# A change to a kernel

A Trainium2 kernel in raw Bass. Each change is traced through the code before it is run; then its result is given, and at the end why.

## The inputs

From the reference program:

~~~python
kernel_name = 'mk_early_fusion_embed_d1_tok_img256_r4_ea58ef'
~~~

The reference program's inputs, by name, type and shape:

~~~text
x: float32 [2, 64, 64, 64]
x_txt: int32 [2, 512]
fside_BS_continuous_positions: float32 [2, 512]
L0_tok_qkv_w: float32 [192, 64]
L0_tok_qkv_b: float32 [192]
L0_tok_proj_w: float32 [64, 64]
L0_tok_proj_b: float32 [64]
L0_txt_emb: float32 [64, 64]
L0_txt_locality_shapes: float32 [64, 4]
L0_txt_w1: float32 [128, 64, 7]
L0_txt_b1: float32 [128]
L0_txt_w2: float32 [64, 128, 5]
L0_txt_b2: float32 [64]
L0_txt_w3: float32 [1, 64, 3]
L0_txt_b3: float32 [1]
L0_txt_multiscale_widths: float32 [4]
L0_txt_scale_weights: float32 [4]
L0_attn_ln1_g: float32 [2, 64]
L0_attn_ln1_b: float32 [2, 64]
L0_attn_w_qkv: float32 [2, 64, 192]
L0_attn_w_out: float32 [2, 64, 64]
L0_attn_b_out: float32 [2, 64]
L0_attn_res_w: float32 [2, 8, 1, 33, 1]
L0_attn_ln2_g: float32 [2, 64]
L0_attn_ln2_b: float32 [2, 64]
L0_attn_w1: float32 [2, 64, 128]
L0_attn_b1: float32 [2, 128]
L0_attn_w2: float32 [2, 128, 64]
L0_attn_b2: float32 [2, 64]
L0_ffn_gate_w: float32 [64, 16]
L0_ffn_gate_b: float32 [16]
L0_ffn_w1: float32 [16, 64, 128]
L0_ffn_w2: float32 [16, 64, 128]
L0_ffn_w3: float32 [16, 128, 64]
~~~

## The kernel

This version passes the check below. Parts that the changes do not touch are left out, as marked.

~~~python
from contextlib import ExitStack
import numpy as np
import concourse.bass as bass
from concourse import mybir
F32 = mybir.dt.float32
I32 = mybir.dt.int32
ALU = mybir.AluOpType
ACT = mybir.ActivationFunctionType
AX = mybir.AxisListType
P = 128
B = 2
C = 64
NH = 8
HD = C // NH
IMG = 64
WIN = 8
NT_IMG = IMG * IMG // P
S_TXT = 512
NT = NT_IMG + S_TXT // P
N_TOK = NT * P
M = 64
GROUP = N_TOK // M
CHUNK = 512
NCH = N_TOK // CHUNK
# ... lines 25 to 30 stand in the diff
    def add(self, name, rows, array):
        array = np.asarray(array)
        self.at[name] = (rows, self.width, array.shape[1])
        self.parts.append((rows, self.width, array))
        self.width += array.shape[1]
    def array(self):
        out = np.zeros((P, self.width), np.float32)
        for (r0, r1), at, a in self.parts:
            out[r0:r1, at:at + a.shape[1]] = a
        return out
    def view(self, tile, name):
        (r0, r1), at, w = self.at[name]
        return tile[r0:r1, at:at + w]
def wait_alone(eng, sem, value, passed):
    eng.wait_ge(sem, value)
    eng.sem_inc(passed, 1)
class Steps:
    def __init__(self, eng, sem):
        self.eng, self.sem, self.base, self.n = eng, sem, 0, 0
# ... lines 50 to 52 left out
    def hold(self):
        self.eng.wait_ge(self.sem, self.base + self.n)
# ... lines 55 to 57 left out
    def leave(self, turns):
        assert self.n == self.per, (self.n, self.per)
        base, n = self.outer
        self.base, self.n = base, n + turns * self.per
def image_attention(nc, ctx, ps, x, wa, cols, h_img):
    NROW = IMG // WIN
    NW = NROW * WIN
    SCALE = float(HD) ** -0.5
    HP = NH // 2
    sb = lambda n, s: ctx.enter_context(nc.sbuf_tensor(n, s, F32))
    sem = lambda n: ctx.enter_context(nc.semaphore(n))
    x_in = sb("x_in", [P, 2, TPC, B, C])
    xT = sb("xT", [P, NROW, CHUNK])
    qT = sb("qT", [P, NROW, CHUNK])
    kT = sb("kT", [P, NROW, CHUNK])
    rope_a = sb("rope_a", [P, 2, CHUNK])
    rope_b = sb("rope_b", [P, 2, CHUNK])
    W = lambda n: cols.view(wa, n)
    ident = W("ident")
# ... lines 77 to 84 left out
    with nc.Block() as block:
        @block.sync
        def _(sp):
            with sp.Fori(0, NROW // 2) as i:
                for u in range(2):
                    sp.wait_ge(s_xu, 2 * i + u + 1)
                    for b in range(B):
                        rows = x[b].rearrange("(i u t y) x c -> i u (y x) t c", u=2, t=TPC, y=2)
                        sp.dma_start(x_in[:, u, :, b, :], rows[i, u]).then_inc(s_x[u], 16)
        @block.tensor
        def _(pe):
            pe.sem_inc(s_xu, 2)
            pe.sem_inc(s_ra, 4)
            with pe.Fori(0, NROW // 2) as i:
                for u in range(2):
# ... lines 100 to 105 left out
                    pe.sem_inc(s_xu, 1)
                    pe.wait_ge(s_xT, 2 * i + u + 1)
                    pe.wait_ge(s_ra, 4 * (2 * i + u) + 4)
                    chunk = xT[:, :, :].rearrange("p (i u) n -> p i u n", u=2)[:, i, u]
                    for n, name in enumerate(("wq", "wq_pair", "wk", "wk_pair")):
                        pe.matmul(ps[:, 1 + n, :], W(name), chunk, start=True, stop=True).then_inc(s_qk, 1)
        @block.scalar
        def _(act):
            with act.Fori(0, NROW // 2) as i:
                for u in range(2):
                    act.wait_ge(s_tr, 2 * i + u + 1)
                    out = xT[:, :, :].rearrange("p (i u) (w y x) -> p i u y w x", u=2, y=WIN, x=WIN)[:, i, u]
                    for y in range(WIN):
                        ins = act.activation(out[:, y], ps[:, 0, y * IMG:(y + 1) * IMG].rearrange(
                            "p (w x) -> p w x", x=WIN), ACT.Copy)
                    ins.then_inc(s_xT, 1)
        @block.vector
        def _(dve):
            dve.sem_inc(s_rd, 1)
            with dve.Fori(0, NROW // 2) as i:
                for u in range(2):
                    for n in range(4):
                        dve.wait_ge(s_qk, 4 * (2 * i + u) + n + 1)
                        if n == 0:
                            dve.wait_ge(s_rd, 2 * i + u + 1)
                        out = (rope_a, rope_b)[n % 2][:, n // 2, :].rearrange("p (w n) -> p w n", w=WIN)
                        dve.scalar_tensor_tensor(
                            out=out, in0=ps[:, 1 + n, :].rearrange("p (w n) -> p w n", w=WIN),
                            scalar=W("bias")[:, n:n + 1], in1=over_windows(("cos", "sin")[n % 2]),
                            op0=ALU.add, op1=ALU.mult).then_inc(s_ra, 1)
        @block.gpsimd
        def _(pool):
            with pool.Fori(0, NROW // 2) as i:
                for u in range(2):
                    pool.wait_ge(s_ra, 4 * (2 * i + u) + 8)
                    for n, dst in enumerate((qT, kT)):
# ... lines 142 to 162 stand in the diff
    s_mx = sem("window_max")
    s_sub = sem("window_sub")
    s_e = sem("window_exp")
    s_pt = sem("window_probsT")
    s_ptc = sem("window_probsT_copied")
    s_pv = sem("window_pv")
    s_iv = sem("window_inverse")
    s_at = sem("window_att")
    s_ot = sem("window_attT")
    s_otc = sem("window_attT_copied")
    s_pr = sem("window_projected")
# ... lines 174 to 226 stand in the diff
            dve.wait_ge(s_init, 1)
            for hp in range(2):
# ... lines 229 to 288 stand in the diff
                        p0 = b * C + y * WIN
                        sp.dma_start(dst[r, y], proj[p0:p0 + WIN, r]).then_inc(s_out, 16)
            sp.wait_ge(s_out, 16 * B * WIN * NROW)
def text_field(nc, ctx, ps, bytes_rep, positions_rep, wt, cols, hh):
    TT = S_TXT // P
    TILES = B * TT
    E = C + 4
    TWO_PI = 6.283185
    K1, K2, K3 = 7, 5, 3
    sb = lambda n, s, d=F32: ctx.enter_context(nc.sbuf_tensor(n, s, d))
    sem = lambda n: ctx.enter_context(nc.semaphore(n))
    W = lambda n: cols.view(wt, n)
    byte = sb("byte", [C, B, S_TXT], I32)
    pos = sb("pos", [P, B, S_TXT])
    onehot = sb("onehot", [C, B, S_TXT + K1 - 1])
    conv1 = sb("conv1", [P, B, S_TXT + K2 - 1])
    conv2 = sb("conv2", [C, B, S_TXT + K3 - 1])
# ... lines 306 to 315 left out
    turns = sb("turns", [P, 2, NS, S_TXT])
    env = sb("envelope", [P, TT, B, NS, S_TXT])
    wave = sb("wave", [P, TT, B, NS, S_TXT])
    packet = turns
# ... lines 320 to 332 left out
    s_a = sem("turns_shifted")
# ... lines 334 to 342 left out
    with nc.Block() as block:
        @block.sync
        def _(sp):
            sp.dma_start(byte[:, :, :], bytes_rep).then_inc(s_in, 16)
            sp.dma_start(pos[:, :, :], positions_rep).then_inc(s_in, 16)
        @block.vector
        def _(dve):
# ... lines 350 to 357 left out
            for half in range(2):
                dve.wait_ge(s_ga, half + 1)
# ... lines 360 to 395 left out
            wide = amp_scale[:].rearrange("p (t c) -> p t c", c=1).broadcast_to([P, TILES, C])
# ... lines 397 to 494 left out
    at = np.linspace(0.0, 1.0, S_TXT, dtype=np.float32).reshape(-1, P).T
# ... lines 496 to 501 left out
        sb = lambda n, s: ctx.enter_context(nc.sbuf_tensor(f"{name}_{n}", s, F32))
# ... lines 503 to 507 left out
        sem = lambda n: ctx.enter_context(nc.semaphore(f"{name}_{n}"))
# ... lines 509 to 552 left out
class Layer:
    HP = NH // 2
    V1 = HD + 1
    VP = 2 * HD + 1
    ITERS = 6
    U = 3
    def __init__(self, nc, ctx, ps, hh, weights, cols):
        self.nc, self.ctx, self.ps, self.hh = nc, ctx, ps, hh
        self.W = lambda n: cols.view(weights, n)
        self.y = self.sb("y", [P, NT, B, C])
        self.sems = {}
    def sb(self, n, s, ctx=None):
        return (ctx or self.ctx).enter_context(self.nc.sbuf_tensor(n, s, F32))
    def sem(self, name):
        if name not in self.sems:
            self.sems[name] = self.ctx.enter_context(self.nc.semaphore(name))
        return self.sems[name]
# ... lines 570 to 577 left out
    s_y = ctx.enter_context(nc.semaphore("y_ready"))
# ... lines 579 to 586 left out
    nc, ps, W, U = L.nc, L.ps, L.W, L.U
    sem = L.sem
    s_n, s_nu, s_t, s_xT, s_xu, s_v, s_vc = (sem("norm1_" + n) for n in (
        "ready", "used", "transposed", "xT_ready", "xT_copied", "values", "values_copied"))
    at = lambda i, u: NCH * turn + U * i + u
# ... lines 592 to 644 left out
def landmarks(L, turn, xnT, ql_diag, kl_diag, X, XT, Z, ZT):
    nc, ps, W, sem = L.nc, L.ps, L.W, L.sem
    G = B * NH
    SCALE = float(HD) ** -0.5
    s_s, s_pr, s_b, s_at, s_e, s_tr, s_tc, s_mx, s_ar, s_m2 = (sem("lm_" + n) for n in (
        "dve", "projected", "diag", "scores", "exp", "transposed", "copied", "max", "all_max", "inputs"))
# ... lines 651 to 655 left out
        mx = L.sb("lm_max", [M, G], stage)
# ... lines 657 to 659 left out
        inv = L.sb("lm_inv", [M, 1], stage)
# ... lines 661 to 717 left out
                wait_alone(pool, s_mx, 2 * turn + 2, L.sem("waits_passed"))
# ... lines 719 to 730 left out
                wait_alone(pe, s_b, turn + 1, L.sem("waits_passed"))
# ... lines 732 to 735 left out
                wait_alone(pe, s_mx, 2 * turn + 1, L.sem("waits_passed"))
# ... lines 737 to 740 left out
def pseudo_inverse(L, turn, X, XT, Z, ZT):
    nc, ps, W, sem = L.nc, L.ps, L.W, L.sem
    G = B * NH
    s_p = sem("pinv_product")
    s_c = sem("pinv_copied")
    with ExitStack() as stage:
        A = L.sb("XZ", [M, G, M], stage)
        T = L.sb("pinv_T", [M, 2, G, M], stage)
        eye = W("ident")[0:M, 0:M].rearrange("p (g n) -> p g n", g=1).broadcast_to([M, NH, M])
        at = lambda i, k: 4 * (L.ITERS * turn + i) + k
        half = lambda b: slice(b * NH, (b + 1) * NH)
        bank = lambda b: ps[0:M, b, :].rearrange("p (g n) -> p g n", n=M)
        with nc.Block() as block:
            @block.tensor
            def _(pe):
                with pe.Fori(0, L.ITERS) as i:
                    def product(k, lhsT, rhs, banks=0, last=True):
                        for g in range(G):
                            ins = pe.matmul(ps[0:M, banks + g // NH, g % NH * M:(g % NH + 1) * M], lhsT(g), rhs(g),
                                            start=True, stop=True)
                        if last:
                            ins.then_inc(s_p, 1)
                    wait_alone(pe, s_c, at(i, 0) + 1, L.sem("waits_passed"))
                    product(0, lambda g: XT[:, g], lambda g: Z[:, g])
                    wait_alone(pe, s_c, at(i, 1) + 1, L.sem("waits_passed"))
                    product(1, lambda g: A[:, g], lambda g: T[:, 0, g])
                    wait_alone(pe, s_c, at(i, 2) + 1, L.sem("waits_passed"))
                    product(2, lambda g: A[:, g], lambda g: T[:, 1, g])
                    wait_alone(pe, s_c, at(i, 3) + 1, L.sem("waits_passed"))
# ... lines 770 to 788 left out
def landmark_values(L, turn, xnT, V, ql_diag, O):
    nc, ps, W, sem = L.nc, L.ps, L.W, L.sem
    HP, VP, G = L.HP, L.VP, B * L.HP
    s_kp, s_kc, s_s, s_cm, s_nm, s_e, s_al, s_t, s_tc, s_td, s_pv, s_o, s_i = (sem("lv_" + n) for n in (
        "k_projected", "k_copied", "scores", "chunk_max", "new_max", "exp", "alpha", "transposed", "copied_act",
        "copied_dve", "pv", "summed", "init"))
    with ExitStack() as stage:
        kT = L.sb("lv_kT", [C, B, CHUNK], stage)
        pr = L.sb("lv_probs", [P, B, HP, CHUNK], stage)
        prT = L.sb("lv_probsT", [P, B, HP, TPC, P], stage)
        cm = L.sb("lv_chunk_max", [P, B, HP], stage)
        mx = L.sb("lv_max", [P, B, HP], stage)
# ... lines 801 to 804 left out
        with nc.Block() as block:
            @block.tensor
            def _(pe):
                with pe.Fori(0, NCH) as c:
                    for b in range(B):
                        wait_alone(pe, s_o, n(c, 0) + 1, L.sem("waits_passed"))
                        chunk = xnT[:, :].rearrange("p (c n) -> p c n", n=CHUNK)[:, c]
# ... lines 812 to 839 left out
                wait_alone(dve, s_i, (B * NCH + 1) * turn + 1, L.sem("waits_passed"))
# ... lines 841 to 871 left out
            def _(act):
                with act.Fori(0, NCH) as c:
# ... lines 874 to 876 left out
                    for b in range(B):
# ... lines 878 to 881 left out
                        act.activation(al[:, b], dl[:, b], ACT.Exp).then_inc(s_al, 1)
                    for b in range(B):
                        for p in range(HP):
                            act.wait_ge(s_t, HP * n(c, b) + p + 1)
                            if p % 2 == 0:
                                act.activation(prT[:, b, p], ps[:, 4 * b + p, :].rearrange(
                                    "p (t n) -> p t n", n=P), ACT.Copy).then_inc(s_tc, 1)
def landmark_weights(L, turn, O, ZT, w_diag):
    nc, ps, W, sem = L.nc, L.ps, L.W, L.sem
    HP, V1, G = L.HP, L.V1, B * L.HP
    s_i, s_o, s_p, s_d = (sem("lw_" + n) for n in ("init", "o_ready", "product", "diag"))
    with ExitStack() as stage:
        inv = L.sb("lw_inv", [P, G], stage)
        On = L.sb("lw_o", [P, G, HD], stage)
        O0 = L.sb("lw_o0", [M, 2, G, HD], stage)
        with nc.Block() as block:
            @block.vector
            def _(dve):
# ... lines 900 to 905 left out
                for q in range(2):
                    rows = slice(q * M, (q + 1) * M)
                    st.tick(dve.memset(w_diag[rows, :, :, q, HD:V1], 1.0))
                    wide = inv[rows].rearrange("p (g e) -> p g e", e=1).broadcast_to([M, G, HD])
# ... lines 910 to 921 left out
            def _(pe):
                wait_alone(pe, s_i, 8 * turn + 8, L.sem("waits_passed"))
                for q in range(2):
                    for g in range(G):
                        b, p = divmod(g, HP)
                        ins = pe.matmul(ps[0:M, q, g * HD:(g + 1) * HD], ZT[:, b * NH + 2 * p + q], O0[:, q, g],
                                        start=True, stop=True)
                ins.then_inc(s_p, 1)
def value_convolution(L, turn, V, res):
    nc, ps, W, sem = L.nc, L.ps, L.W, L.sem
# ... lines 932 to 934 left out
    before = W("band_before").rearrange("p (h n) -> p h n", h=NH)
    after = W("band_after").rearrange("p (h n) -> p h n", h=NH)
    with nc.Block() as block:
        @block.tensor
        def _(pe):
            for n in range(NU):
                h, b = divmod(n, B)
                p, q = divmod(h, 2)
                vals = V[:, :, b, p, q * HD:(q + 1) * HD]
                if n >= 8:
                    pe.wait_ge(s_cc, NU * turn + n - 7)
                out = ps[:, n % 8, 0:NT * HD].rearrange("p (t d) -> p t d", d=HD)
                pe.matmul(out, near[:, h], vals[:, 1:NT + 1], start=True, stop=False)
                pe.matmul(out, before[:, h], vals[:, 0:NT], start=False, stop=False)
                pe.matmul(out, after[:, h], vals[:, 2:NT + 2], start=False, stop=True).then_inc(s_c, 1)
        def copy(eng, fn, parity):
            for n in range(NU):
                h, b = divmod(n, B)
                eng.wait_ge(s_c, NU * turn + n + 1)
                fn(res[:, :, b, h * HD:(h + 1) * HD], ps[:, n % 8, 0:NT * HD].rearrange(
                    "p (t d) -> p t d", d=HD)).then_inc(s_cc, 1)
        @block.vector
        def _(dve):
            copy(dve, dve.tensor_copy, 0)
def attend(L, turn, xnT, kl_diag, w_diag, res, y):
    nc, ps, W, sem = L.nc, L.ps, L.W, L.sem
    HP, V1 = L.HP, L.V1
    s_qp, s_qc, s_s, s_mx, s_sub, s_e, s_t, s_tc, s_pv, s_iv, s_a, s_ar, s_ot, s_otc, s_pr, s_y, s_b = (
# ... lines 963 to 1047 stand in the diff
                with pool.Fori(0, NCH) as c:
                    rows = y[:, :, :, :].rearrange("p (c t) b e -> p c t b e", t=TPC)[:, c]
# ... lines 1050 to 1070 stand in the diff
        "ready", "transposed", "xT_ready", "hidden", "gelu", "out", "bias_added", "y"))
    at = lambda i, u: NCH * turn + U * i + u
    with ExitStack() as stage:
        xn = L.sb("ff_xn", [P, U, TPC, B, C], stage)
        xs = L.sb("ff_xs", [P, U, CHUNK], stage)
        hd = L.sb("ff_hidden", [P, U, B, CHUNK], stage)
        with nc.Block() as block:
            @block.gpsimd
            def _(pool):
                wide = W("b2").rearrange("p (t b c) -> p t b c", t=1, b=1).broadcast_to([P, TPC, B, C])
                with pool.Fori(0, NCH // U) as i:
                    for u in range(U):
                        pool.tensor_tensor(chunk_of(y, i, u), chunk_of(y, i, u), wide, ALU.add).then_inc(s_b, 1)
            @block.vector
            def _(dve):
                with dve.Fori(0, NCH // U) as i:
                    for u in range(U):
                        normed(dve, norm, xn[:, u], i, u).then_inc(s_n, 1)
                    for u in range(U):
                        dve.wait_ge(s_o, at(i, u) + 1)
                        dve.wait_ge(s_b, at(i, u) + 1)
                        dve.tensor_tensor(chunk_of(y, i, u), chunk_of(y, i, u), ps[:, 6 + u % 2, :].rearrange(
                            "p (t b c) -> p t b c", t=TPC, b=B), ALU.add).then_inc(s_y, 1)
            @block.tensor
            def _(pe):
                with pe.Fori(0, NCH // U) as i:
                    for u in range(U):
                        pe.wait_ge(s_n, at(i, u) + 1)
                        for t in range(TPC):
                            ins = pe.transpose(ps[:, u, t * P:(t + 1) * P],
                                               xn[:, u, t].rearrange("p b c -> p (b c)"), W("ident"))
                        ins.then_inc(s_t, 1)
                    for u in range(U):
                        pe.wait_ge(s_x, at(i, u) + 1)
                        for b in range(B):
                            k = B * u + b
                            bank = (3, 4, 5)[k % 3]
                            if k >= 3:
                                pe.wait_ge(s_g, B * at(i, 0) + k - 2)
                            pe.matmul(ps[:, bank, :], W(f"w1_{b}"), xs[:, u], start=True, stop=True).then_inc(s_h, 1)
                    for u in range(U):
                        pe.wait_ge(s_g, B * at(i, u) + B)
                        if u == 2:
                            pe.wait_ge(s_y, at(i, 0) + 1)
# ... lines 1115 to 1119 left out
                    pe.wait_ge(s_y, at(i, 0) + U)
            @block.scalar
            def _(act):
                with act.Fori(0, NCH // U) as i:
                    for u in range(U):
                        act.wait_ge(s_t, at(i, u) + 1)
                        act.activation(xs[:, u], ps[:, u, :], ACT.Identity, bias=W("ln2_b"),
                                       scale=W("ln2_g")).then_inc(s_x, 1)
                    for u in range(U):
                        for b in range(B):
                            k = B * u + b
                            act.wait_ge(s_h, B * at(i, 0) + k + 1)
                            act.activation(hd[:, u, b], ps[:, (3, 4, 5)[k % 3], :], ACT.Gelu,
                                           bias=W("b1")).then_inc(s_g, 1)
def attention_layer(L, turn, norm):
    y, HP = L.y, L.HP
    with ExitStack() as stage:
        norm.run(y, 1 + 2 * turn)
        xnT = L.sb("xnT", [P, N_TOK], stage)
        V_padded = L.sb("V", [P, NT + 2, B, HP, L.VP], stage)
        V = V_padded[:, 1:NT + 1]
        w_diag = L.sb("w_diag", [P, B, HP, 2, L.V1], stage)
        kl_diag = L.sb("kl_diag", [C, B, NH, M], stage)
        res = L.sb("res", [P, NT, B, C], stage)
        project_values(L, turn, norm, xnT, V, V_padded)
        with ExitStack() as inner:
            X, XT, Z, ZT = (L.sb(n, [M, B * NH, M], inner) for n in ("X", "XT", "Z", "ZT"))
# ... lines 1147 to 1156 left out
NE = 16
HID = 128
TOP = 2
def route(nc, ctx, ps, norm, xT, gate, W):
    U = Layer.U
    sem = lambda n: ctx.enter_context(nc.semaphore("route_" + n))
    s_n, s_nu, s_t, s_x, s_xu, s_l, s_lg = map(sem, ("ready", "used", "transposed", "xT_ready", "xT_copied",
                                                    "logits", "logits_copied"))
    s_d, s_e = sem("dve"), sem("exp")
    with ExitStack() as stage:
        sb = lambda n, s: stage.enter_context(nc.sbuf_tensor("rt_" + n, s, F32))
# ... lines 1168 to 1174 left out
        with nc.Block() as block:
            @block.vector
            def _(dve):
# ... lines 1178 to 1193 left out
                wide = lambda k: small[:, k].rearrange("p (n e) -> p n e", e=1).broadcast_to([P, NT * B, NE])
# ... lines 1195 to 1252 left out
def experts(nc, ctx, ps, xT, gate, w1, w2, w3, hh):
    sem = lambda n: ctx.enter_context(nc.semaphore("moe_" + n))
# ... lines 1255 to 1257 left out
    sb = lambda n, s: ctx.enter_context(nc.sbuf_tensor("moe_" + n, s, F32))
# ... lines 1259 to 1263 left out
    unit = lambda e, c, b: B * NCH * e + B * c + b
# ... lines 1265 to 1364 left out
    twice = lambda a: np.tile(np.asarray(a).reshape(-1, 1), (B, 1))
# ... lines 1366 to 1387 left out
    near, before, after = (banded(s).transpose(1, 0, 2) for s in (0, -P, P))
# ... lines 1389 to 1391 left out
def build(nc, x, bytes_rep, positions_rep, w_img, w_txt, w_att, w_moe, w1, w2, w3, h_img, out, cols):
    with ExitStack() as ctx:
        ps = ctx.enter_context(nc.psum_tensor("ps", [P, 8, 512], F32))
        hh = ctx.enter_context(nc.sbuf_tensor("hh", [P, NT, B, C], F32))
        sem = lambda n: ctx.enter_context(nc.semaphore(n))
# ... lines 1397 to 1435 left out
                        wait_alone(sp, s_l, 16 * turn + 16, L.sem("waits_passed"))
# ... lines 1437 to 1463 left out
    pair = np.arange(C) ^ 1
    wq, wk, wv = w[0:C], w[C:2 * C], w[2 * C:3 * C]
# ... lines 1466 to 1471 left out
    c.add("bias_v", all_rows, np.tile(bv, (P, B)))
    c.add("wproj", all_rows, both(i["L0_tok_proj_w"].T))
    c.add("bias_proj", all_rows, np.tile(i["L0_tok_proj_b"], (P, 2)))
    half = HD // 2
# ... lines 1476 to 1509 left out
~~~

## The check

Each version is built for the chip and then run in the instruction-level simulator with its race detector on. The run must end, and the outputs must be finite and agree with the reference within bounds. A version can fail by a data race, a semaphore race, a deadlock, NaN or inf, wrong values, a read of memory that it has not written, or a refusal by the build. The simulator fills memory that was never written with NaN and refuses most reads of bytes that still belong to an earlier tile. The race detector takes semaphore waits and drains, with what follows from them, as order. Queue order serves between TensorE's matmuls and transposes, except in the row-tile case below; on another engine it does not order a compute instruction's write after an earlier compute instruction's read, whatever the distance. It also counts as data races, when nothing orders them, two engines on one PSUM bank and 32-partition quadrant, reads included; two matmuls from different row tiles of one tiling mode into one bank and quadrant; and two Pool instructions in which different Q7 cores both read or both write the same 16 partitions, the cores being counted from each operand's start partition. A wait on an engine's compute instruction covers its earlier compute instructions. Most reads of SBUF or PSUM bytes last written under another tensor's name are refused, padding included.

## Change 1, to the kernel above

~~~diff
--- before.py
+++ after.py
@@ -25,6 +25,22 @@
 TPC = CHUNK // P
 NS = 4
 ROUND = 1.5 * 2.0 ** 23
+def pipelined(eng, n, stages):
+    deepest = max(lag for lag, _ in stages)
+    turns = (deepest + 1) // 2
+    def peeled(h):
+        for lag, emit in stages:
+            if 0 <= h - lag < n:
+                emit(*divmod(h - lag, 2))
+    for h in range(2 * turns):
+        peeled(h)
+    with eng.Fori(0, n // 2 - turns) as i:
+        for lane in range(2):
+            for lag, emit in stages:
+                back, k = divmod(lane - lag, 2)
+                emit(i + turns + back, k)
+    for h in range(n, n + deepest):
+        peeled(h)
 class Columns:
     def __init__(self):
         self.at, self.width, self.parts = {}, 0, []
@@ -142,21 +158,24 @@
                         out = dst[:, :, :].rearrange("p (i u) n -> p i u n", u=2)[:, i, u]
                         ins = pool.tensor_tensor(out, rope_a[:, n], rope_b[:, n], ALU.add)
                     ins.then_inc(s_rd, 1)
-    q_diag = sb("q_diag", [P, 2, B, C])
-    k_diag = sb("k_diag", [P, 2, NH, C])
-    x_twice = sb("x_twice", [P, 2, 2, C])
-    scores = sb("scores", [P, 2, NH * C])
-    probs = sb("probs", [P, 2, NH * C])
-    probsT = sb("probsT", [P, 2, NH * C])
+    q_diag = sb("q_diag", [P, 4, B, C])
+    k_diag = sb("k_diag", [P, 4, NH, C])
+    x_twice = sb("x_twice", [P, 4, 2, C])
+    scores = sb("scores", [P, 4, NH * C])
+    probs = sb("probs", [P, 4, NH * C])
+    probsT = sb("probsT", [P, 4, NH * C])
     V1 = HD + 1
-    v_diag = sb("v_diag", [P, 2, HP, B, 2, V1])
-    row_max = sb("row_max", [P, 2, NH])
-    row_inv = sb("row_inv", [P, 2, NH])
-    att = sb("att", [P, 2, NH, HD])
-    attT = sb("attT", [P, P])
+    v_diag = sb("v_diag", [P, 4, HP, B, 2, V1])
+    row_max = sb("row_max", [P, 4, NH])
+    row_inv = sb("row_inv", [P, 2, 2, NH])
+    att = sb("att", [P, 2, 2, NH, HD])
+    attT = sb("attT", [P, 2, P])
     proj = sb("proj", [P, NROW, WIN, C])
+    warm = sb("warm_exp", [P, 1])
     s_op = sem("window_operands")
+    s_xt = sem("window_x_twice")
     s_opu = sem("window_operands_used")
+    s_vu = sem("window_x_twice_used")
     s_s = sem("window_scores")
     s_v = sem("window_values")
     s_vd = sem("window_v_diag")
@@ -174,53 +193,72 @@
     s_prc = sem("window_projected_copied")
     s_init = sem("window_init")
     s_out = sem("h_img_stored")
-    nturn = NW // 2
-    unit = lambda i, u: 2 * i + u
+    turns = NW // 4
+    pair = lambda i, lane: 2 * i + lane
+    win = lambda i, lane, u: 4 * i + 2 * lane + u
+    def window(t, i, lane, u):
+        v = t[:, :, :].rearrange("p r (w n) -> p (r w) n", n=C).rearrange("p (i k) n -> p i k n", k=4)
+        return v[:, i, 2 * lane + u].rearrange("p (a n) -> p a n", a=1)
     with nc.Block() as block:
         @block.gpsimd
         def _(pool):
             batches = W("batch_of").rearrange("p (b n) -> p b n", n=1).broadcast_to([P, B, C])
             heads = W("head_of").rearrange("p (h n) -> p h n", n=1).broadcast_to([P, NH, C])
-            with pool.Fori(0, nturn) as i:
-                for u in range(2):
-                    win = lambda t: t[:, :, :].rearrange("p r (w n) -> p (r w) n", n=C).rearrange(
-                        "p (i u) n -> p i u n", u=2)[:, i, u]
-                    pool.wait_ge(s_opu, unit(i, u) + 1)
-                    pool.tensor_tensor(q_diag[:, u], win(qT).rearrange("p (a n) -> p a n", a=1).broadcast_to(
-                        [P, B, C]), batches, ALU.mult)
-                    pool.tensor_copy(x_twice[:, u], win(xT).rearrange("p (a n) -> p a n", a=1).broadcast_to([P, 2, C]))
-                    pool.tensor_tensor(k_diag[:, u], win(kT).rearrange("p (a n) -> p a n", a=1).broadcast_to(
-                        [P, NH, C]), heads, ALU.mult).then_inc(s_op, 1)
+            with pool.Fori(0, turns) as i:
+                for lane in range(2):
+                    for u in range(2):
+                        k = 2 * lane + u
+                        pool.wait_ge(s_opu, win(i, lane, u) + 1)
+                        pool.tensor_tensor(q_diag[:, k], window(qT, i, lane, u).broadcast_to([P, B, C]), batches,
+                                           ALU.mult)
+                        pool.tensor_tensor(k_diag[:, k], window(kT, i, lane, u).broadcast_to([P, NH, C]), heads,
+                                           ALU.mult).then_inc(s_op, 1)
         @block.tensor
         def _(pe):
-            pe.sem_inc(s_opu, 2)
+            pe.sem_inc(s_opu, 4)
+            pe.sem_inc(s_vu, 2)
+            pe.sem_inc(s_prc, 2)
             pe.wait_ge(s_init, 2)
-            with pe.Fori(0, nturn) as i:
+            def product(i, lane):
                 for u in range(2):
-                    pe.wait_ge(s_op, unit(i, u) + 1)
-                    pe.matmul(ps[:, u, :], q_diag[:, u].rearrange("p b n -> p (b n)"),
-                              k_diag[:, u].rearrange("p h n -> p (h n)"), start=True, stop=True).then_inc(s_s, 1)
-                    pe.matmul(ps[:, 2 + u, 0:P], x_twice[:, u].rearrange("p a n -> p (a n)"), W("wv"),
-                              start=True, stop=True).then_inc(s_v, 1)
+                    k = 2 * lane + u
+                    pe.wait_ge(s_op, win(i, lane, u) + 1)
+                    pe.matmul(ps[:, k, :], q_diag[:, k].rearrange("p b n -> p (b n)"),
+                              k_diag[:, k].rearrange("p h n -> p (h n)"), start=True, stop=True).then_inc(s_s, 1)
+            def values(i, lane):
+                pe.wait_ge(s_xt, win(i, lane, 0) + 2)
                 for u in range(2):
-                    pe.wait_ge(s_v, unit(i, u) + 1)
-                    pe.sem_inc(s_opu, 1)
-                    pe.wait_ge(s_e, unit(i, u) + 1)
+                    ins = pe.matmul(ps[:, 4 + lane, u * P:(u + 1) * P],
+                                    x_twice[:, 2 * lane + u].rearrange("p a n -> p (a n)"), W("wv"),
+                                    start=True, stop=True)
+                ins.then_inc(s_v, 1)
+            def transposes(i, lane):
+                for u in range(2):
+                    k = 2 * lane + u
+                    pe.wait_ge(s_e, win(i, lane, u) + 1)
                     for n in range(HP):
-                        ins = pe.transpose(ps[:, u, n * P:(n + 1) * P], probs[:, u, n * P:(n + 1) * P], ident)
+                        ins = pe.transpose(ps[:, k, n * P:(n + 1) * P], probs[:, k, n * P:(n + 1) * P], ident)
                     ins.then_inc(s_pt, 1)
+            def outputs(i, lane):
+                pe.wait_ge(s_vd, pair(i, lane) + 1)
+                pe.wait_ge(s_prc, pair(i, lane) + 1)
                 for u in range(2):
-                    pe.wait_ge(s_vd, unit(i, u) + 1)
-                    pe.wait_ge(s_ptc, unit(i, u) + 1)
+                    k = 2 * lane + u
+                    pe.wait_ge(s_ptc, win(i, lane, u) + 1)
                     for n in range(HP):
-                        ins = pe.matmul(ps[:, 4 + u, n * 4 * V1:(n + 1) * 4 * V1], probsT[:, u, n * P:(n + 1) * P],
-                                        v_diag[:, u, n].rearrange("p b h e -> p (b h e)"), start=True, stop=True)
-                    ins.then_inc(s_pv, 1)
-                pe.wait_ge(s_at, 2 * i + 2)
-                pe.transpose(ps[:, 6, 0:P], att[:, :].rearrange("p u h d -> p (u h d)"), ident).then_inc(s_ot, 1)
-                pe.wait_ge(s_otc, i + 1)
-                pe.matmul(ps[:, 7, 0:P], attT[:], W("wproj"), start=True, stop=True).then_inc(s_pr, 1)
-                pe.wait_ge(s_prc, i + 1)
+                        ins = pe.matmul(ps[:, 6 + lane, (u * HP + n) * 4 * V1:(u * HP + n + 1) * 4 * V1],
+                                        probsT[:, k, n * P:(n + 1) * P],
+                                        v_diag[:, k, n].rearrange("p b h e -> p (b h e)"), start=True, stop=True)
+                ins.then_inc(s_pv, 1)
+            def turned(i, lane):
+                pe.wait_ge(s_at, pair(i, lane) + 1)
+                pe.transpose(ps[:, 6 + lane, 3 * P:4 * P], att[:, lane].rearrange("p u h d -> p (u h d)"),
+                             ident).then_inc(s_ot, 1)
+            def projected(i, lane):
+                pe.wait_ge(s_otc, pair(i, lane) + 1)
+                pe.matmul(ps[:, 6 + lane, 0:P], attT[:, lane], W("wproj"), start=True, stop=True).then_inc(s_pr, 1)
+            pipelined(pe, 2 * turns, [(1, transposes), (0, product), (2, turned), (1, outputs), (0, values),
+                                      (2, projected)])
         @block.vector
         def _(dve):
             dve.memset(v_diag[:], 0.0).then_inc(s_init, 1)
@@ -229,60 +267,79 @@
                 ins = dve.memset(v_diag[hp * C:(hp + 1) * C, :, :, :, hp, HD:V1], 1.0)
             ins.then_inc(s_init, 1)
             dve.wait_ge(s_init, 2)
-            bias_v = W("bias_v").rearrange("p (b n e h d) -> p b n e h d", b=B, n=HP, e=1, h=2)
-            with dve.Fori(0, nturn) as i:
+            bias_v = W("bias_v").rearrange("p (b n h d) -> p b n h d", b=B, n=HP, h=2)
+            def softmax(i, lane):
+                s3 = lambda k: ps[:, k, :].rearrange("p (h n) -> p h n", h=NH)
                 for u in range(2):
-                    dve.wait_ge(s_s, unit(i, u) + 1)
-                    s3 = ps[:, u, :].rearrange("p (h n) -> p h n", h=NH)
-                    dve.tensor_reduce(row_max[:, u], s3, AX.X, ALU.max).then_inc(s_mx, 1)
+                    dve.wait_ge(s_s, win(i, lane, u) + 1)
+                    dve.sem_inc(s_opu, 1)
+                    k = 2 * lane + u
+                    dve.tensor_reduce(row_max[:, k], s3(k), AX.X, ALU.max).then_inc(s_mx, 1)
                 for u in range(2):
-                    dve.wait_ge(s_v, unit(i, u) + 1)
+                    dve.wait_ge(s_mx, win(i, lane, u) + 1)
+                    k = 2 * lane + u
+                    wide = row_max[:, k].rearrange("p (h n) -> p h n", n=1).broadcast_to([P, NH, C])
+                    dve.tensor_tensor(scores[:, k].rearrange("p (h n) -> p h n", h=NH), s3(k), wide,
+                                      ALU.subtract).then_inc(s_sub, 1)
+            def values(i, lane):
+                dve.wait_ge(s_v, pair(i, lane) + 1)
+                dve.sem_inc(s_vu, 1)
+                for u in range(2):
                     for hp in range(2):
                         rows = slice(hp * C, (hp + 1) * C)
-                        src = ps[rows, 2 + u, 0:P].rearrange("p (b n h d) -> p b n h d", b=B, n=HP, h=2)
-                        ins = dve.tensor_tensor(v_diag[rows, u, :, :, hp, 0:HD].rearrange("p n b d -> p b n d"),
-                                                src[:, :, :, hp], bias_v[rows, :, :, 0, hp], ALU.add)
-                    ins.then_inc(s_vd, 1)
-                for u in range(2):
-                    s3 = ps[:, u, :].rearrange("p (h n) -> p h n", h=NH)
-                    dve.wait_ge(s_mx, unit(i, u) + 1)
-                    mx = row_max[:, u].rearrange("p (h n) -> p h n", n=1).broadcast_to([P, NH, C])
-                    dve.tensor_tensor(scores[:, u].rearrange("p (h n) -> p h n", h=NH), s3, mx,
-                                      ALU.subtract).then_inc(s_sub, 1)
-                for u in range(2):
-                    dve.wait_ge(s_pv, unit(i, u) + 1)
-                    out = ps[:, 4 + u, 0:HP * 4 * V1].rearrange("p (n b h e) -> p n b h e", n=HP, b=B, h=2)
-                    for b in range(B):
-                        rows = slice(b * C, (b + 1) * C)
-                        ins = dve.reciprocal(row_inv[rows, u].rearrange("p (n h) -> p n h", h=2), out[rows, :, b, :, HD])
-                    ins.then_inc(s_iv, 1)
-                for u in range(2):
-                    dve.wait_ge(s_iv, unit(i, u) + 1)
-                    out = ps[:, 4 + u, 0:HP * 4 * V1].rearrange("p (n b h e) -> p n b h e", n=HP, b=B, h=2)
-                    for b in range(B):
-                        rows = slice(b * C, (b + 1) * C)
-                        inv = row_inv[rows, u].rearrange("p (n h e) -> p n h e", h=2, e=1).broadcast_to([C, HP, 2, HD])
-                        ins = dve.tensor_tensor(att[rows, u].rearrange("p (n h) d -> p n h d", h=2),
-                                                out[rows, :, b, :, 0:HD], inv, ALU.mult)
-                    ins.then_inc(s_at, 1)
-                dve.wait_ge(s_pr, i + 1)
-                dst = proj[:, :, :, :].rearrange("p r w c -> p (r w c)").rearrange("p (i n) -> p i n", n=2 * C)
-                dve.tensor_tensor(dst[:, i], ps[:, 7, 0:P], W("bias_proj"), ALU.add).then_inc(s_prc, 1)
+                        src = ps[rows, 4 + lane, u * P:(u + 1) * P].rearrange("p (b n h d) -> p b n h d", b=B, n=HP, h=2)
+                        ins = dve.tensor_tensor(
+                            v_diag[rows, 2 * lane + u, :, :, hp, 0:HD].rearrange("p n b d -> p b n d"),
+                            src[:, :, :, hp], bias_v[rows, :, :, hp], ALU.add)
+                ins.then_inc(s_vd, 1)
+            def normalise(i, lane):
+                dve.wait_ge(s_pv, pair(i, lane) + 1)
+                out = ps[:, 6 + lane, 0:2 * HP * 4 * V1].rearrange("p (n b h e) -> p n b h e", n=2 * HP, b=B, h=2)
+                for b in range(B):
+                    rows = slice(b * C, (b + 1) * C)
+                    ins = dve.reciprocal(row_inv[rows, lane].rearrange("p u (n h) -> p (u n) h", h=2),
+                                         out[rows, :, b, :, HD])
+                ins.then_inc(s_iv, 1)
+                dve.wait_ge(s_iv, pair(i, lane) + 1)
+                for b in range(B):
+                    rows = slice(b * C, (b + 1) * C)
+                    inv = row_inv[rows, lane].rearrange("p u (n h e) -> p (u n) h e", h=2, e=1)
+                    ins = dve.tensor_tensor(att[rows, lane].rearrange("p u (n h) d -> p (u n) h d", h=2),
+                                            out[rows, :, b, :, 0:HD], inv.broadcast_to([C, 2 * HP, 2, HD]), ALU.mult)
+                ins.then_inc(s_at, 1)
+            def projected(i, lane):
+                dve.wait_ge(s_pr, pair(i, lane) + 1)
+                dst = proj[:, :, :, :].rearrange("p r w c -> p (r w c)").rearrange("p (i k n) -> p i k n", k=2, n=2 * C)
+                dve.tensor_tensor(dst[:, i, lane], ps[:, 6 + lane, 0:P], W("bias_proj"), ALU.add).then_inc(s_prc, 1)
+            pipelined(dve, 2 * turns, [(0, softmax), (1, normalise), (0, values), (2, projected)])
         @block.scalar
         def _(act):
-            with act.Fori(0, nturn) as i:
+            act.activation(warm[:], ident[:, 0:1], ACT.Exp)
+            def twice(i, lane):
                 for u in range(2):
-                    act.wait_ge(s_sub, unit(i, u) + 1)
-                    act.activation(probs[:, u], scores[:, u], ACT.Exp, scale=SCALE).then_inc(s_e, 1)
+                    k = 2 * lane + u
+                    if u == 0:
+                        act.wait_ge(s_vu, pair(i, lane) + 1)
+                    act.activation(x_twice[:, k], window(xT, i, lane, u).broadcast_to([P, 2, C]),
+                                   ACT.Copy).then_inc(s_xt, 1)
+            def exponentials(i, lane):
                 for u in range(2):
-                    act.wait_ge(s_pt, unit(i, u) + 1)
-                    act.activation(probsT[:, u], ps[:, u, :], ACT.Copy).then_inc(s_ptc, 1)
-                act.wait_ge(s_ot, i + 1)
-                act.activation(attT[:], ps[:, 6, 0:P], ACT.Copy).then_inc(s_otc, 1)
+                    k = 2 * lane + u
+                    act.wait_ge(s_sub, win(i, lane, u) + 1)
+                    act.activation(probs[:, k], scores[:, k], ACT.Exp, scale=SCALE).then_inc(s_e, 1)
+            def probabilities(i, lane):
+                for u in range(2):
+                    k = 2 * lane + u
+                    act.wait_ge(s_pt, win(i, lane, u) + 1)
+                    act.activation(probsT[:, k], ps[:, k, :], ACT.Copy).then_inc(s_ptc, 1)
+            def turned(i, lane):
+                act.wait_ge(s_ot, pair(i, lane) + 1)
+                act.activation(attT[:, lane], ps[:, 6 + lane, 3 * P:4 * P], ACT.Copy).then_inc(s_otc, 1)
+            pipelined(act, 2 * turns, [(1, probabilities), (0, twice), (2, turned), (0, exponentials)])
         @block.sync
         def _(sp):
             with sp.Fori(0, NROW) as r:
-                sp.wait_ge(s_prc, (r + 1) * (WIN // 2))
+                sp.wait_ge(s_prc, (r + 1) * (WIN // 2) + 2)
                 for b in range(B):
                     dst = h_img[b].rearrange("(r y w x) c -> r y x w c", r=NROW, y=WIN, w=WIN)
                     for y in range(WIN):
@@ -963,85 +1020,86 @@
         sem("at_" + n) for n in ("q_projected", "q_copied", "scores", "max", "sub", "exp", "transposed", "copied",
                                  "pv", "inverse", "normalised", "with_res", "outT", "outT_copied", "projected", "y",
                                  "bias_added"))
-    H = TPC // 2
     with ExitStack() as stage:
-        qT = L.sb("at_qT", [C, B, CHUNK], stage)
+        qT = L.sb("at_qT", [C, 2, B, P], stage)
         sc = L.sb("at_scores", [P, 4, NH * M], stage)
         prT = L.sb("at_probsT", [P, 4, HP, P], stage)
         mx = L.sb("at_max", [P, 4, NH], stage)
         inv = L.sb("at_inv", [P, 2, B * NH], stage)
         o = L.sb("at_out", [P, 2, B, NH, HD], stage)
         oT = L.sb("at_outT", [P, 2, P], stage)
-        n = lambda c, half, k: 4 * H * (NCH * turn + c) + 4 * half + k
-        m = lambda c, half, t: 2 * H * (NCH * turn + c) + 2 * half + t
+        m = lambda i, lane: NT * turn + 2 * i + lane
+        n = lambda i, lane, b: B * (NT * turn + 2 * i + lane) + b
+        tile = lambda a, i, lane: a[:, :, :, :].rearrange("p (i k) b e -> p i k b e", k=2)[:, i, lane]
         with nc.Block() as block:
             @block.tensor
             def _(pe):
-                with pe.Fori(0, NCH) as c:
-                    chunk = xnT[:, :].rearrange("p (c n) -> p c n", n=CHUNK)[:, c]
-                    for b in range(B):
-                        pe.matmul(ps[0:C, b, :], W(f"wq{b}"), chunk, start=True, stop=True).then_inc(s_qp, 1)
-                    for half in range(H):
-                        pe.wait_ge(s_qc, B * (NCH * turn + c) + B)
-                        for k in range(4):
-                            t, b = divmod(k, B)
-                            tok = (2 * half + t) * P
-                            pe.matmul(ps[:, k, :], qT[:, b, tok:tok + P],
-                                      kl_diag[:, b].rearrange("p h m -> p (h m)"), start=True, stop=True).then_inc(s_s, 1)
-                        for k in range(4):
-                            pe.wait_ge(s_e, n(c, half, k) + 1)
-                            for p in range(HP):
-                                ins = pe.transpose(ps[:, k, p * P:(p + 1) * P], sc[:, k, p * P:(p + 1) * P], W("ident"))
-                            ins.then_inc(s_t, 1)
-                        for k in range(4):
-                            t, b = divmod(k, B)
-                            pe.wait_ge(s_tc, n(c, half, k) + 1)
-                            for p in range(HP):
-                                ins = pe.matmul(ps[:, 4 + t, (b * HP + p) * 2 * V1:(b * HP + p + 1) * 2 * V1], prT[:, k, p],
-                                                w_diag[:, b, p].rearrange("p q e -> p (q e)"), start=True, stop=True)
-                            ins.then_inc(s_pv, 1)
-                        for t in range(2):
-                            pe.wait_ge(s_ar, m(c, half, t) + 1)
-                            pe.transpose(ps[:, 6 + t, 0:P], o[:, t].rearrange("p b h d -> p (b h d)"),
-                                         W("ident")).then_inc(s_ot, 1)
-                        for t in range(2):
-                            pe.wait_ge(s_otc, m(c, half, t) + 1)
-                            pe.matmul(ps[:, 6 + t, 0:P], oT[:, t], W("w_out"), start=True, stop=True).then_inc(s_pr, 1)
-                        pe.wait_ge(s_y, m(c, half, 0) + 2)
+                def queries(i, lane):
+                    wait_alone(pe, s_y, m(i, lane) + 2 * turn + 1, sem("waits_passed"))
+                    toks = xnT[:, :].rearrange("p (i k n) -> p i k n", k=2, n=P)[:, i, lane]
+                    for b in range(B):
+                        ins = pe.matmul(ps[0:C, 6 + lane, b * P:(b + 1) * P], W(f"wq{b}"), toks, start=True, stop=True)
+                    ins.then_inc(s_qp, 1)
+                def product(i, lane):
+                    pe.wait_ge(s_qc, m(i, lane) + 1)
+                    for b in range(B):
+                        pe.matmul(ps[:, 2 * lane + b, :], qT[:, lane, b], kl_diag[:, b].rearrange("p h m -> p (h m)"),
+                                  start=True, stop=True).then_inc(s_s, 1)
+                def transposes(i, lane):
+                    for b in range(B):
+                        k = 2 * lane + b
+                        pe.wait_ge(s_e, n(i, lane, b) + 1)
+                        for p in range(HP):
+                            ins = pe.transpose(ps[:, k, p * P:(p + 1) * P], sc[:, k, p * P:(p + 1) * P], W("ident"))
+                        ins.then_inc(s_t, 1)
+                def outputs(i, lane):
+                    for b in range(B):
+                        pe.wait_ge(s_tc, n(i, lane, b) + 1)
+                        for p in range(HP):
+                            at = (b * HP + p) * 2 * V1
+                            ins = pe.matmul(ps[:, 4 + lane, at:at + 2 * V1], prT[:, 2 * lane + b, p],
+                                            w_diag[:, b, p].rearrange("p q e -> p (q e)"), start=True, stop=True)
+                    ins.then_inc(s_pv, 1)
+                def turned(i, lane):
+                    pe.wait_ge(s_ar, m(i, lane) + 1)
+                    pe.transpose(ps[:, 6 + lane, 2 * P:3 * P], o[:, lane].rearrange("p b h d -> p (b h d)"),
+                                 W("ident")).then_inc(s_ot, 1)
+                def projected(i, lane):
+                    pe.wait_ge(s_otc, m(i, lane) + 1)
+                    pe.matmul(ps[:, 6 + lane, 3 * P:4 * P], oT[:, lane], W("w_out"), start=True,
+                              stop=True).then_inc(s_pr, 1)
+                pe.sem_inc(s_y, 2)
+                pipelined(pe, NT, [(2, transposes), (1, product), (3, turned), (2, outputs), (0, queries),
+                                   (3, projected)])
             @block.vector
             def _(dve):
+                def softmax(i, lane):
+                    s3 = lambda b: ps[:, 2 * lane + b, :].rearrange("p (h m) -> p h m", h=NH)
+                    for b in range(B):
+                        dve.wait_ge(s_s, n(i, lane, b) + 1)
+                        dve.tensor_reduce(mx[:, 2 * lane + b], s3(b), AX.X, ALU.max).then_inc(s_mx, 1)
+                    for b in range(B):
+                        dve.wait_ge(s_mx, n(i, lane, b) + 1)
+                        wide = mx[:, 2 * lane + b].rearrange("p (h m) -> p h m", m=1).broadcast_to([P, NH, M])
+                        dve.tensor_tensor(sc[:, 2 * lane + b].rearrange("p (h m) -> p h m", h=NH), s3(b), wide,
+                                          ALU.subtract).then_inc(s_sub, 1)
+                def normalise(i, lane):
+                    pv = ps[:, 4 + lane, 0:B * NH * V1].rearrange("p (g e) -> p g e", e=V1)
+                    dve.wait_ge(s_pv, m(i, lane) + 1)
+                    dve.reciprocal(inv[:, lane], pv[:, :, HD]).then_inc(s_iv, 1)
+                    dve.wait_ge(s_iv, m(i, lane) + 1)
+                    wide = inv[:, lane].rearrange("p (g e) -> p g e", e=1).broadcast_to([P, B * NH, HD])
+                    dve.tensor_tensor(o[:, lane].rearrange("p b h d -> p (b h) d"), pv[:, :, 0:HD], wide,
+                                      ALU.mult).then_inc(s_a, 1)
+                    dve.wait_ge(s_a, m(i, lane) + 1)
+                    both_b = o[:, lane].rearrange("p b h d -> p b (h d)")
+                    dve.tensor_tensor(both_b, both_b, tile(res, i, lane), ALU.add).then_inc(s_ar, 1)
+                def projected(i, lane):
+                    dve.wait_ge(s_pr, m(i, lane) + 1)
+                    dve.tensor_tensor(tile(y, i, lane), tile(y, i, lane), ps[:, 6 + lane, 3 * P:4 * P].rearrange(
+                        "p (b e) -> p b e", b=B), ALU.add).then_inc(s_y, 1)
                 wait_alone(dve, s_b, NCH * turn + NCH, L.sem("waits_passed"))
-                with dve.Fori(0, NCH) as c:
-                    tile = lambda a, half, t: a[:, :, :, :].rearrange(
-                        "p (c t) b e -> p c t b e", t=TPC)[:, c, 2 * half + t]
-                    for half in range(H):
-                        s3 = lambda k: ps[:, k, :].rearrange("p (h m) -> p h m", h=NH)
-                        for k in range(4):
-                            dve.wait_ge(s_s, n(c, half, k) + 1)
-                            dve.tensor_reduce(mx[:, k], s3(k), AX.X, ALU.max).then_inc(s_mx, 1)
-                        for k in range(4):
-                            dve.wait_ge(s_mx, n(c, half, k) + 1)
-                            wide = mx[:, k].rearrange("p (h m) -> p h m", m=1).broadcast_to([P, NH, M])
-                            dve.tensor_tensor(sc[:, k].rearrange("p (h m) -> p h m", h=NH), s3(k), wide,
-                                              ALU.subtract).then_inc(s_sub, 1)
-                        pv = lambda t: ps[:, 4 + t, 0:B * NH * V1].rearrange("p (g e) -> p g e", e=V1)
-                        for t in range(2):
-                            dve.wait_ge(s_pv, n(c, half, 2 * t) + 2)
-                            dve.reciprocal(inv[:, t], pv(t)[:, :, HD]).then_inc(s_iv, 1)
-                        for t in range(2):
-                            dve.wait_ge(s_iv, m(c, half, t) + 1)
-                            wide = inv[:, t].rearrange("p (g e) -> p g e", e=1).broadcast_to([P, B * NH, HD])
-                            dve.tensor_tensor(o[:, t].rearrange("p b h d -> p (b h) d"), pv(t)[:, :, 0:HD], wide,
-                                              ALU.mult).then_inc(s_a, 1)
-                        for t in range(2):
-                            dve.wait_ge(s_a, m(c, half, t) + 1)
-                            dve.tensor_tensor(o[:, t].rearrange("p b h d -> p b (h d)"),
-                                              o[:, t].rearrange("p b h d -> p b (h d)"), tile(res, half, t),
-                                              ALU.add).then_inc(s_ar, 1)
-                        for t in range(2):
-                            dve.wait_ge(s_pr, m(c, half, t) + 1)
-                            dve.tensor_tensor(tile(y, half, t), tile(y, half, t), ps[:, 6 + t, 0:P].rearrange(
-                                "p (b e) -> p b e", b=B), ALU.add).then_inc(s_y, 1)
+                pipelined(dve, NT, [(1, softmax), (2, normalise), (3, projected)])
             @block.gpsimd
             def _(pool):
                 wide = W("b_out").rearrange("p (t b c) -> p t b c", t=1, b=1).broadcast_to([P, TPC, B, C])
@@ -1050,21 +1108,25 @@
                     pool.tensor_tensor(rows, rows, wide, ALU.add).then_inc(s_b, 1)
             @block.scalar
             def _(act):
-                with act.Fori(0, NCH) as c:
-                    for b in range(B):
-                        act.wait_ge(s_qp, B * (NCH * turn + c) + b + 1)
-                        act.activation(qT[:, b], ps[0:C, b, :], ACT.Copy).then_inc(s_qc, 1)
-                    for half in range(H):
-                        for k in range(4):
-                            act.wait_ge(s_sub, n(c, half, k) + 1)
-                            act.activation(sc[:, k], sc[:, k], ACT.Exp).then_inc(s_e, 1)
-                        for k in range(4):
-                            act.wait_ge(s_t, n(c, half, k) + 1)
-                            act.activation(prT[:, k], ps[:, k, :].rearrange("p (h n) -> p h n", n=P),
-                                           ACT.Copy).then_inc(s_tc, 1)
-                        for t in range(2):
-                            act.wait_ge(s_ot, m(c, half, t) + 1)
-                            act.activation(oT[:, t], ps[:, 6 + t, 0:P], ACT.Copy).then_inc(s_otc, 1)
+                def queries(i, lane):
+                    act.wait_ge(s_qp, m(i, lane) + 1)
+                    act.activation(qT[:, lane], ps[0:C, 6 + lane, 0:B * P].rearrange("p (b n) -> p b n", b=B),
+                                   ACT.Copy).then_inc(s_qc, 1)
+                def exponentials(i, lane):
+                    for b in range(B):
+                        k = 2 * lane + b
+                        act.wait_ge(s_sub, n(i, lane, b) + 1)
+                        act.activation(sc[:, k], sc[:, k], ACT.Exp).then_inc(s_e, 1)
+                def probabilities(i, lane):
+                    for b in range(B):
+                        k = 2 * lane + b
+                        act.wait_ge(s_t, n(i, lane, b) + 1)
+                        act.activation(prT[:, k], ps[:, k, :].rearrange("p (h n) -> p h n", n=P),
+                                       ACT.Copy).then_inc(s_tc, 1)
+                def turned(i, lane):
+                    act.wait_ge(s_ot, m(i, lane) + 1)
+                    act.activation(oT[:, lane], ps[:, 6 + lane, 2 * P:3 * P], ACT.Copy).then_inc(s_otc, 1)
+                pipelined(act, NT, [(2, probabilities), (3, turned), (1, exponentials), (0, queries)])
 def feed_forward(L, turn, norm, y):
     nc, ps, W, sem, U = L.nc, L.ps, L.W, L.sem, L.U
     s_n, s_t, s_x, s_h, s_g, s_o, s_b, s_y = (sem("ff_" + n) for n in (
~~~

### Trace

1. Hunks in order.
- `pipelined` helper: peeled head, `Fori`, peeled tail.
- Window buffers go from 2 to 4 slots (`q_diag`, `k_diag`, `x_twice`, `scores`, `probs`, `probsT`, `v_diag`, `row_max`). `row_inv` and `att` get a lane dim, `attT` two slots. `warm`, `s_xt` and `s_vu` are new.
- Window blocks: banks 0-3 scores and transposes, 4-5 values, 6-7 outputs, turned and projected. Semaphores `s_opu`, `s_vu`, `s_prc` are primed by PE; the sync wait gains `+ 2`.
- `attend`: `qT` becomes `[C, 2, B, P]`. Indices `m`, `n`, `tile` are redefined over `(i, lane)`. Banks are 0-3 scores, 4-5 outputs, 6-7 queries, turned and projected. `s_y` is primed with 2, and all three engines are pipelined with lags up to 3.

2. `pipelined`, window case: n = 2*16 = 32, deepest 2, turns = 1. The head covers h = 0, 1; `Fori(0, 15)` covers h = 2..31; the tail covers 32, 33. In the loop, lag 1 at lane 0 gives `divmod(-1, 2)` = (-1, 1), so at i=0 the pair is 2*(0+1-1)+1 = 1 = h-1. Correct. For attend, n = NT = 36, deepest 3, turns 2: head h = 0..3, `Fori(0, 16)` h = 4..35, tail 36..38. Each stage runs exactly 36 times.

3. Window order on PE at step h: transposes(h-1), product(h), turned(h-2), outputs(h-1), values(h), projected(h-2). DVE: softmax(h), normalise(h-1), values(h), projected(h-2). ACT: probabilities(h-1), twice(h), turned(h-2), exponentials(h).
Does any wait point forward? `outputs` waits `s_prc` >= pair+1 with 2 primed, so it needs projected(pair-2). For pair p it sits at step p+1, while PE's projected(p-2) sits at step p. That is earlier, so it is satisfied. `values(h)` needs `s_xt` from twice(h), which needs `s_vu` >= h+1, that is values(h-2). ACT's probabilities(h-1) ahead of it needs only the transposes that PE issued first. No cycle.

4. Window banks. Is bank k overwritten by product(h+2) while ACT still copies from it? outputs(h) at step h+1 has waited `s_ptc` for that window, so no. The `s_vu` increment precedes DVE's read of bank 4+lane. Does that free the bank too early? PE's values(h+2) follows outputs(h), which waited `s_vd`, incremented after that read. Closed. In bank 6+lane, outputs use columns 0..287 and turned uses 384..511; `s_at`, `s_otc` and `s_prc` separate PE writes from the DVE and ACT reads.

5. Window SBUF reuse. `scores[:, k]` is rewritten by softmax(h+2). DVE has by then waited `s_pv` for h in normalise(h), and that follows `s_e`. `probsT` for h+2 is written after `s_pt`(h+2), issued by PE after outputs(h). `v_diag` is rewritten after `s_pv`(h+1). `row_inv` and `att` are rewritten at normalise(h+2), after DVE projected(h) has waited `s_pr`(h). `q_diag` and `k_diag` wait win+1 against 4 primed, so the previous use in that slot has passed `s_s`.

6. Primed increments: can the PE's `pe.sem_inc(s_prc, 2)` race with DVE's? DVE's first `s_prc` increment follows `s_pr`, from a PE matmul issued after the priming. The same holds for `s_opu` and `s_vu`. Sync row 0 waits 4+2 = 6, which is four pairs plus the prime. Correct. Shapes: `row_inv[rows, lane]` of [C,2,8] regroups to [C,8,2], matching `out[rows, :, b, :, HD]`, whose n runs over 8. `warm` reads `ident`, which holds loaded weights.

7. Attend on PE at step h, from `[(2, transposes), (1, product), (3, turned), (2, outputs), (0, queries), (3, projected)]`: transposes(h-2), product(h-1), turned(h-3), outputs(h-2), queries(h), projected(h-3). DVE: softmax(h-1), normalise(h-2), projected(h-3).
`queries` waits `wait_alone(pe, s_y, m(i, lane) + 2 * turn + 1, ...)`. Is that met by something already issued? Take turn 0, where `pe.sem_inc(s_y, 2)` gives 2.
- h=0: queries(0), m=0, needs 1. Passes.
- h=1: product(0) needs `s_qc` >= 1, from ACT queries(0). Passes. queries(1) needs 2. Passes.
- h=2: transposes(0) needs `s_e` 1 and 2. ACT exponentials(0) at its step 1 gives them after DVE softmax(0). product(1) needs `s_qc` >= 2, from ACT queries(1), and passes. outputs(0) needs `s_tc` 1 and 2 from ACT probabilities(0), and passes. queries(2), i=1, lane=0, m=2, needs `s_y` >= 3.

8. Who gives the third count? Only DVE `projected(0)` increments `s_y` in this block, with `.then_inc(s_y, 1)` after `dve.wait_ge(s_pr, m(i, lane) + 1)`, here `s_pr` >= 1. `s_pr` comes from PE `projected(0)`, which has lag 3 and is first emitted at step 3, behind the blocked queries(2) on the same PE queue. PE turned(0) is behind it too. So PE waits on DVE and DVE waits on PE.

9. Could the count be misread? For later turns the previous ones left (36+2)*turn, and the wait is 36*turn + h + 2*turn + 1. The requirement is again h-1 DVE increments, so pair h-2 must be complete at step h, while it completes only at step h+1. A prime of 2 represents two lanes, but the pair lives for four steps (lags 0 to 3). The window block has no such conflict, because its bank 6+lane is claimed at lag 1 and released at lag 2. `s_y` is `at_y`; the feed-forward one is `ff_y`, so no other printed line raises it. ACT meanwhile stops at its step 2 in queries(2), on `s_qp` >= 3, which is equally blocked.

10. Remaining attend places: `sc` and `prT` have four slots keyed by 2*lane+b. product(h-1) overwrites banks that outputs(h-3) at the previous step has already waited `s_tc` for. `qT[:, lane]` is rewritten by ACT after `s_qp` of pair h, issued after product(h-2). These order properly, so no race is seen before the stall. Space: attend shrinks `qT`, and the window stage grows by about 19 KiB, a total that cannot be formed from the printed lines.

11. Weighing: the window stage traces clean. The attend stage stops on every schedule, in its first turn, when PE reaches queries(2) in the peeled head. The forecast is a deadlock between PE's `s_y` wait and DVE's `s_pr` wait.

Verdict before the run: it deadlocks (chance of passing: 3 in 100).

### Result

The version deadlocked.

~~~text
DeadlockException: Deadlock detected!
simulate(): machine quiescent with 10 timeline(s) still parked — deadlock:
  Core 0: PE waits for DVE, DVE waits for PE.
  The program has branches, so an instruction said to be still to come may never run.
  Core 0: PE is stuck at I-3293 (EventSemaphore, just before kernel.py:1041): at_y (Sem214) is 2 and must be >= 3. DVE I-3606 (TensorTensor, kernel.py:1099) would add 1, but comes 8 instructions after I-3590, where DVE is stuck; 6 more instructions would add to it.
  Core 0: DVE is stuck at I-3590 (TensorReduce, kernel.py:1080): at_scores (Sem201) is 4 and must be >= 5. PE I-3247 (Matmult, kernel.py:1046) adds 1 on each pass of its loop, and PE is stuck in that loop at I-3293; 11 more instructions would add to it.
  Core 0: ACT is stuck at I-3795 (Activation, kernel.py:1113): at_q_projected (Sem199) is 2 and must be >= 3. PE I-3243 (Matmult, kernel.py:1041) adds 1 on each pass of its loop, and PE is stuck in that loop at I-3293; 5 more instructions would add to it.
  Core 0: PL is stuck at I-3938 (EventSemaphore): barr
~~~

## Trying a fix

Steps 7 to 9 found this: PE I-3293 is `queries` of pair 2, with `at_y` at 2 and needing 3. Pair h-4 is the last one projected into bank `6 + lane` by then, so the prime must be 4, in the wait's per-turn term too.

~~~diff
--- before.py
+++ after.py
@@ -1036,5 +1036,5 @@
             def _(pe):
                 def queries(i, lane):
-                    wait_alone(pe, s_y, m(i, lane) + 2 * turn + 1, sem("waits_passed"))
+                    wait_alone(pe, s_y, m(i, lane) + 4 * turn + 1, sem("waits_passed"))
                     toks = xnT[:, :].rearrange("p (i k n) -> p i k n", k=2, n=P)[:, i, lane]
                     for b in range(B):
@@ -1069,5 +1069,5 @@
                     pe.matmul(ps[:, 6 + lane, 3 * P:4 * P], oT[:, lane], W("w_out"), start=True,
                               stop=True).then_inc(s_pr, 1)
-                pe.sem_inc(s_y, 2)
+                pe.sem_inc(s_y, 4)
                 pipelined(pe, NT, [(2, transposes), (1, product), (3, turned), (2, outputs), (0, queries),
                                    (3, projected)])
~~~

`queries(h)` now needs h-3 DVE increments, so projection h-4, issued one PE step earlier, suffices. Bank `6 + lane` stays guarded: `product(h-2)` waited `s_qc` before `queries(h)`, `product(h-1)` waits it before `turned(h-3)`, and `s_otc` precedes `projected`. Each turn adds 40, which matches `4 * turn` plus `NT * turn`. The risk is a race, in the rewritten `attend`, that the stall kept from showing. Chance of passing: 88 in 100.

The patched version passed the check.

The run confirms that every pair now gets through `attend`, with no race in either rewritten block; the patched version was not run on a chip. The patch cures the fault: `queries(h)` still waits for the DVE read of projection h-4 in its bank, and the order it drops, behind projection h-2, could never be supplied. It gives up no part of the change, and no other printed wait has the same slip.

## Why change 1 failed

A wait can be met only by increments that do not themselves depend on what follows that wait, in its own engine's stream or through another engine's waits; lagging the stages of a loop can break this. This follows from the code's counts and program order. Before the change, `pe.wait_ge(s_y, m(c, half, 0) + 2)` stood after the same half's `projected` matmuls, so its increments were already on their way. A chip would hang too (not run), because the semaphore cycle does not depend on timing.

The trace in hindsight. Steps 7 to 9 decided it: the count by hand and the stop of ACT in `queries(2)` are what the message shows. Step 8's "PE waits on DVE and DVE waits on PE" holds, but step 11 is false in "DVE's `s_pr` wait": DVE parks earlier, in `softmax(2)` on `s_s`, before it reaches `projected(0)`. Step 10 is false in "about 19 KiB": the window buffers grow by 5185 floats per partition, 20740 bytes, or 20.25 KiB. The first result settles that the window block ran through and that the build found space. Race freedom in later attend steps was not reached in that run; the pass of the patched version supports it.

To carry over. When a loop is software-pipelined by lag, check each reuse wait against the step in which its release is emitted on every engine: here the primed count has to cover the pairs in flight between the waiting stage and the releasing stage (lags 0 to 3, four steps), not the two lanes. It must also not be larger than the reuse allows: with 5, `queries(h)` would no longer wait for the DVE read of projection h-4 in its bank.
